# A change to a kernel

A Trainium2 kernel in raw Bass. Each change is traced through the code before it is run; then its result is given, and at the end why.

## The inputs

From the reference program:

~~~python
kernel_name = 'mk_xattn_ffn_d4_seqx_r8_6f2d93'
~~~

The reference program's inputs, by name, type and shape:

~~~text
x: float32 [1, 1024, 128]
ctx_1024: float32 [1, 6404, 128]
mask_BxSxS2_bf1: bool [1, 1024, 6404]
L0_xattn_Wq: float32 [128, 128]
L0_xattn_bq: float32 [128]
L0_xattn_Wk: float32 [128, 128]
L0_xattn_bk: float32 [128]
L0_xattn_Wv: float32 [128, 128]
L0_xattn_bv: float32 [128]
L0_xattn_Wo: float32 [128, 128]
L0_xattn_bo: float32 [128]
L0_ffn_w_gate: float32 [128, 8]
L0_ffn_c_fc: float32 [8, 128, 384]
L0_ffn_c_proj: float32 [8, 192, 128]
L1_xattn_W_q: float32 [128, 128]
L1_xattn_b_q: float32 [128]
L1_xattn_W_k: float32 [128, 128]
L1_xattn_b_k: float32 [128]
L1_xattn_W_v: float32 [128, 128]
L1_xattn_b_v: float32 [128]
L1_xattn_W_out: float32 [128, 128]
L1_xattn_b_out: float32 [128]
L1_ffn_norm_w: float32 [128]
L1_ffn_router_w: float32 [128, 8]
L1_ffn_w1: float32 [8, 128, 256]
L1_ffn_w3: float32 [8, 128, 256]
L1_ffn_w2: float32 [8, 256, 128]
L2_xattn_Wq: float32 [128, 128]
L2_xattn_Wk: float32 [128, 128]
L2_xattn_Wv: float32 [128, 128]
L2_xattn_Wo: float32 [128, 128]
L2_ffn_router_w: float32 [128, 8]
L2_ffn_router_b: float32 [8]
L2_ffn_expert_up: float32 [8, 512, 128]
L2_ffn_expert_down: float32 [8, 128, 512]
L3_xattn_W_q: float32 [128, 128]
L3_xattn_b_q: float32 [128]
L3_xattn_W_k: float32 [128, 128]
L3_xattn_b_k: float32 [128]
L3_xattn_W_v: float32 [128, 128]
L3_xattn_b_v: float32 [128]
L3_xattn_W_o: float32 [128, 128]
L3_xattn_b_o: float32 [128]
L3_ffn_Wr: float32 [8, 128]
L3_ffn_br: float32 [8]
L3_ffn_Wl1: float32 [8, 128, 512]
L3_ffn_bl1: float32 [8, 512]
L3_ffn_Wl2: float32 [8, 256, 128]
L3_ffn_bl2: float32 [8, 128]
L3_ffn_biases_N: float32 [8]
~~~

## The kernel

This version passes the check below. Parts that the changes do not touch are left out, as marked.

~~~python
import math
from collections import deque, namedtuple
from contextlib import ExitStack
import concourse.bass as bass
from concourse import mybir
ALU = mybir.AluOpType
ACT = mybir.ActivationFunctionType
AX = mybir.AxisListType
F32 = mybir.dt.float32
F16 = mybir.dt.float16
U32 = mybir.dt.uint32
U16 = mybir.dt.uint16
U8 = mybir.dt.uint8
I32 = mybir.dt.int32
P = 128
D = 128
T = 1024
NT = T // P
KEYS = 6404
HEADS, DH = 16, 8
HG = 4
NG = HEADS // HG
ROWS = P // HG
STACK = 3 * DH
QB = 512
QT = QB // P
KT = -(-KEYS // P)
CH = 512
NCH = -(-KEYS // CH)
# ... lines 30 to 37 left out
E = 8
# ... lines 39 to 41 left out
PIECES = QT * HG
RING = 6
HALF_QB = QB // 2
CTX_RING = 2
CTX_FIRST = 8
DVE_SPLITS = 4
FIRST_SPLITS = 4
W_RING = 6
W_LEN = 516
H_RING = 4
GELUS = 3
HID_RING = 2 * GELUS
ST = 2 * QB // P + E - 1
# ... lines 55 to 70 stand in the diff
PARTS = len(K_PIECES) + NDIF
FFN = [dict(fs=96, nk=2, gated=True, loops=1, alpha=1.0, beta=0.0),
       dict(fs=128, nk=2, gated=True, loops=2, alpha=1e-9, beta=1.0),
       dict(fs=128, nk=4, gated=False, loops=1, alpha=1.0, beta=0.0),
       dict(fs=128, nk=2, gated=True, loops=1, alpha=0.0, beta=1.0)]
# ... lines 76 to 79 left out
def exp_no(p, kt, half):
    return EXPS * p + 2 * kt + half
def values_of_exp(e):
    return e // EXPS, e % EXPS // 2
def piece_end(i):
    return KEYS if i == len(K_PIECES) - 1 else K_PIECES[i][1] * P
def frees(p, i):
# ... lines 87 to 94 stand in the diff
    return slice(c * CH, c * CH + chunk_of(c))
def difference(i):
# ... lines 97 to 124 stand in the diff
    return 2 if l else FIRST_SPLITS
def split_slot(l, n):
    return n % split_ring(l)
# ... lines 128 to 138 left out
def phase(p):
    return PHASES[p]
# ... lines 141 to 162 left out
def pass_before(u, lp):
    order = [x for v in range(8) for x in passes(v)]
# ... lines 165 to 170 left out
def weights_used(what, key):
    return ("down" if what == "wout" else "agc" if unit(key[0])[0] == 3 else "up"), key
def fetch_before(what, key):
    i = FETCHES.index((what, key))
    return weights_used(*FETCHES[i - W_RING]) if i >= W_RING else None
# ... lines 176 to 182 stand in the diff
def last_use(what, key):
    if what == "kv":
        return "vc" if key[2] else "kc", key[:2]
    if what == "up":
        return "agc" if FFN[unit(key[0])[0]]["gated"] else "upc", key
    return dict(score="exp", dif="relu", max="red", flipmax="finc", oT="norm", oflip="oflipc", oproj="resid", xT="xTc", logit="routea", count="slota",
# ... lines 189 to 191 left out
def in_pairs(s):
    if s.home:
        return s.home == "pair"
    what, key = s.what, s.key
    if what == "up":
        return not by_dve(*key[:2])
    return what in ("score", "dif") or what == "kv" and key[0] < 3 or what == "qproj" and key[0] in (-2, -1, 0, 1, 2, 5)
def raises(s):
    l = s.key[0] // 2 if s.what.startswith("route") else 0
# ... lines 201 to 207 stand in the diff
            "slotc": 4, "slotd": 4, "routed": 3 if l else 5 + unit(s.key[0])[1] if s.what == "routed" else 3, "bqs": 2, "mflag": 2}.get(s.what, 1)
class Order:
    def __init__(self, steps):
        self.steps = steps
        self.count, self.where, self.wslot = {}, {}, {}
        self.pair, self.before_pair = {}, {}
# ... lines 214 to 216 left out
        for s in steps:
# ... lines 218 to 242 left out
            if (s.what, s.key) in held:
                k = held.pop((s.what, s.key))
                idle.append((self.bank[k], (s.what, s.key)))
    @staticmethod
    def more(s):
        if s.what == "kload":
            return 4 * (s.key[1] == len(K_PIECES) - 1)
        return {("wffn", 1): 1, ("wffn", 2): 1, ("wffn", 3): 2}.get((s.what, s.key[0]), 0) - (s.what == "wffn")
# ... lines 251 to 256 stand in the diff
            return f"d_ctx{s.key[1] % ctx_ring(s.key[0])}"
        if s.what in ("xload", "yget"):
            return f"d_{s.what}{s.key[2]}"
        if s.what in ("win", "wout"):
# ... lines 261 to 267 left out
    def sem(self, what, *key):
        return self.where[what, key][:2] if (what, key) in self.where else (None, 0)
    def before(self, what, *key):
        name, n, k = self.where[what, key]
        return n - k
def kv_steps(l):
    out = []
    for c in range(NCH):
# ... lines 276 to 282 stand in the diff
        out += [Step("SP", "kput", (l, n)) for n in new]
    return out
def norm_steps(u, tag):
    out = []
    if tag in ("f", "a"):
        out += [Step("DVE", "sum", (u, tag)), Step("DVE", "mean", (u, tag)), Step("POOL", "center", (u, tag))]
# ... lines 289 to 299 left out
    by = "DVE" if by_dve(u, lp) or l == 3 else "ACT"
# ... lines 301 to 380 left out
    return [s._replace(home="pair") if s.what == "up" else s for s in finish_steps(7)]
HOLD = dict(
    PE=dict(score=0.216, av=0.853, up=0.89, down=0.45, kv=0.858, qproj=0.858, oproj=0.89, logit=0.79, oT=0.39, xT=0.39, gT=0.39, oflip=0.39, bias=0.6, flipmax=0.39,
            cwT=0.34, count=0.5),
    ACT=dict(exp=0.905, relu=0.905, drain=0.48, qsplit=1.33, kc=0.59, rexp=0.14, msum=1.45, gelu=0.5, tanh=0.29),
    DVE=dict(red=0.607, both=0.615, norm=0.21, rden=0.17, fina=0.26, finb=0.11, mean=0.1, routea=0.2, routeb=0.3, routee=0.56, routef=0.34, routeg=0.34,
             routeh=0.33, routej=0.2, routek=0.17, routel=0.3, routec=0.9, routed=0.5, ysum=0.85, bqs=0.27, b2s=0.1, kc=0.67, slota=0.45, slotb=0.45,
             slotc=0.6, slotd=0.6, gatea=0.36, gateb=0.36, yc=0.21, qsplit=1.23),
    POOL=dict(gatea=0.65, gateb=1.45, ksplit=1.82, fill=0.56, zcopy=0.56, var=0.16, rstd=1.0, square=1.0, scale=1.0, center=1.0, win=1.3, wout=1.3,
              scat=5.2, yget=5.2, rexp=0.3),
    SP={})
# ... lines 392 to 395 left out
def steps_before(s):
    w, key = s.what, s.key
# ... lines 398 to 422 left out
    if w == "fill":
        p, = key
# ... lines 425 to 443 stand in the diff
    if w == "wattn":
        return [(x, (2 * (key[0] - 3) + 1, NG - 1)) for x in ("qproj", "qsplit")]
    if w == "wo":
        return [("resid", (2 * (key[0] - 2) + 1,))]
    if w == "wffn":
# ... lines 449 to 455 left out
    last = FFN[l]["loops"] - 1
    if w in ("bvadd", "boadd", "oflip", "oflipc", "oproj", "resid", "zcopy", "zadd"):
        return dict(bvadd=[("norm", (end_of(u),)), ("wo", (l,))], boadd=[("wo", (l,))],
                    oflip=[("xTc", (u - 1, "a")), ("bvadd", (u,)), ("norm", (end_of(u),))], oflipc=[("oflip", key)],
                    oproj=[("oflipc", key), ("wo", (l,))], resid=[("oproj", key), ("boadd", key)], zcopy=[("scale", (u, "f"))],
                    zadd=[("ysum", (u, last, 1))])[w]
# ... lines 462 to 489 left out
    before = pass_before(u, lp)
# ... lines 491 to 524 left out
    def __init__(self, items, at=0):
        self.items, self.at = items, at
# ... lines 527 to 537 left out
class Plan:
    def __init__(self, units):
        self.before = {}
        self.units = units
        self.first, self.last = NG * units[0], NG * units[-1] + NG - 1
        phases = range(self.first, self.last + 1)
        self.after = [p + 1 for p in phases if p + 1 < 32 and softmax(phase(p + 1)[0])]
# ... lines 545 to 579 left out
        self.single, self.both, self.difs = [deque(), deque()], [deque(), deque()], deque()
# ... lines 581 to 600 left out
    def finished(self, s, t):
# ... lines 602 to 605 left out
        if k in self.holds:
            kind, i = self.holds.pop(k)
# ... lines 608 to 611 left out
    def engines(self):
        more = True
        while more:
            more = False
            for e in ("ACT", "DVE", "POOL", "SP"):
                while self.free[e] <= self.t:
# ... lines 618 to 639 left out
                    more = True
# ... lines 641 to 689 left out
        elif 2 in self.ring:
# ... lines 691 to 705 left out
    def lag(self, i):
# ... lines 707 to 712 left out
        p, kt, half = self.scores[0] if self.scores else (self.last + 1, 0, 0)
        return p * KT + kt - self.paced.get((q[0].what, q[0].key), 0)
    def ahead(self):
        if self.p is None or not self.scores:
            return 1.0
        p, kt, half = self.scores[0]
        return self.p - 1 - p + (self.issued + 2 * self.begun) / (self.singles + 2 * len(self.difs) + 2 * self.begun) - (kt + 3) / KT
    def placed_at(self, s):
        if s.what in ("up", "kv", "qproj"):
# ... lines 722 to 730 left out
    def choose(self):
# ... lines 732 to 741 left out
        if self.scores:
            p, kt, half = self.scores[0]
# ... lines 744 to 754 left out
        dif = None
        if self.p is not None and self.difs and not self.both[0] and not self.both[1]:
            d = Step("PE", "dif", (self.p, self.difs[0]))
            used = [self.done.get(x, 1e9) for x in steps_before(Step("ACT", "relu", d.key))[1:] if x in self.todo]
            if self.issued >= self.singles * self.begun // (len(self.difs) + self.begun) and max(used, default=0.0) <= self.t + 0.4 and self.can(d):
                dif = d
        if dif and (score is None or self.prefer_dif()):
            half = DIFS[dif.key[1]][1]
# ... lines 763 to 874 left out
        assert not self.scores and not self.avs and self.p is None and not any(q for x in self.heads.values() for q in x)
# ... lines 876 to 908 left out
def opening_steps():
    out = []
    def queries(u, at):
# ... lines 912 to 914 left out
        for s in finish_steps(u):
            at += gaps[s.what]
            out.append((at, s))
    queries(-2, 0)
    queries(-1, 50)
    out.extend((0 if c < 4 else 1, Step("SP", "ctx", (0, c))) for c in range(CTX_FIRST))
# ... lines 921 to 929 stand in the diff
        out += [(at + 2, Step("SP", "kput", (0, n))) for n in new]
        if c % 2 or c == NCH - 1:
# ... lines 932 to 953 stand in the diff
    def __init__(self, engine, sem):
        self.engine, self.sem, self.seen = engine, sem, {}
    def wait_ge(self, name, n):
        if n > self.seen.get(name, 0):
            self.engine.wait_ge(self.sem[name], n)
            self.seen[name] = n
class Chain:
    def __init__(self, engine, sem, n=0):
        self.engine, self.sem, self.n, self.first = engine, sem, n, n
# ... lines 963 to 969 left out
def build(nc, A, out):
    ctx = ExitStack()
    with ctx:
        def sb(name, shape, dt=F32):
            return ctx.enter_context(nc.sbuf_tensor(name, shape, dt))
        pe, act, dve, pool, sp = nc.tensor, nc.scalar, nc.vector, nc.gpsimd, nc.sync
# ... lines 976 to 985 left out
        K = [sb(n, [P, KW + NDIF * CH], F16) for n in ("KA", "KB")]
        above = sb("above", [P, 2, CH])
        V = [sb("VA", [P, KT, HEADS, VC]), sb("VB", [P, KT, HEADS, VC])]
        ctxc = sb("ctxc", [P, CTX_RING, CH])
        Qst = sb("Qst", [P, NG, T], F16)
        QP = [sb(f"QP{i}", [P, QB], F16) for i in range(3)]
# ... lines 992 to 1008 left out
        Wq = [sb(f"Wq{i}", [P, NG, P]) for i in range(2)]
        Wk = [sb(f"Wk{i}", [P, P]) for i in range(2)]
        Wv = [sb(f"Wv{i}", [P, P]) for i in range(2)]
        bqr = [sb(f"bqr{i}", [P, NG]) for i in range(2)]
        bk = [sb(f"bk{i}", [P, 1]) for i in range(2)]
# ... lines 1014 to 1020 stand in the diff
        normw = sb("normw", [P, D])
        b2 = b2d = normw[0:E, :]
# ... lines 1023 to 1043 left out
        xslot, yslot = (nc.dram_tensor(n, [SLOTS, D], F32, kind="Internal").ap() for n in ("xslot", "yslot"))
        idx = sb("idx", [P, QT, E], U32)
        r1 = sb("r1", [P, 3, QT])
        msum = sb("msum", [P, PIECES])
        mflag = sb("mflag", [P, 2])
        mcount = sb("mcount", [P, 1], I32)
# ... lines 1050 to 1065 left out
        row_u8 = slots[:].bitcast(U8)[:, 0:KEYS]
        vmean = gates[:, 2560:2560 + D]
        bigI = gates[:, 2560 + D:2560 + D + P // 2].bitcast(F16)
        gamma, beta = (cst[:, i:i + 1] for i in range(2))
        LEAST = -3.0e38
# ... lines 1071 to 1077 stand in the diff
        cleared = range(min(h.num for h in sem.values()), max(h.num for h in sem.values()) + 1)
        assert len(cleared) == len(sem)
        d_const = ctx.enter_context(nc.semaphore("d_const"))
        made = ctx.enter_context(nc.semaphore("made"))
        consts = 0
        def rows(h):
            return slice(ROWS * h, ROWS * h + ROWS)
# ... lines 1085 to 1101 left out
        def pair_of(o, what, *key):
            i = 2 * o.pair[what, key]
            return S[:, i:i + 2, :] if i < 4 else MX[:, 0:2, :]
        def bank_of(o, what, *key):
# ... lines 1106 to 1111 stand in the diff
        def values(o, l, c):
            bank, kts = bank_of(o, "kv", l, c, 1), tiles_of(c)
            for part in ([t for t in kts if keys_of(t) == P], [t for t in kts if keys_of(t) < P]):
# ... lines 1115 to 1126 left out
        def tensor(o):
# ... lines 1128 to 1138 left out
            for s in o.of("PE"):
                if s.what == "score":
                    p, kt, half = s.key
                    l, b, g = phase(p)
                    pair_free("score", p, kt, half)
                    pair = pair_of(o, "score", p, kt, half)
# ... lines 1145 to 1149 left out
                    for i, (a, e) in enumerate(K_PIECES):
                        if kt == a:
                            own.wait_ge(*o.sem("kload", p, i))
                    if kt == LAST:
                        own.wait_ge(*o.sem("krows", 1))
                    if kt == LAST:
                        pe.matmul(pair[:, 0, :], Kleft[p % 2][:], QP[p % 3][:], start=True, stop=True).then_inc(sem["score"], 1)
# ... lines 1157 to 1161 left out
                elif s.what == "av":
                    p, kt, i = s.key
                    l, b, g = phase(p)
                    cols = slice(0 if s.home == "whole" else i * HALF_QB, (i + 1) * HALF_QB)
# ... lines 1166 to 1169 left out
                    for h in range(HG):
                        if kt == LAST:
                            v, at = Vleft[l % 2][:, g * HG + h, :], prob[:, e % RING, cols]
                        else:
                            v, at = V[l % 2][:, kt, g * HG + h, :], prob[:, (e + h // 2) % RING, h % 2 * QB + cols.start:h % 2 * QB + cols.stop]
                        last = pe.matmul(AV[ROWS * h:ROWS * h + VC, cols], v, at, start=kt == 0, stop=kt == LAST)
                    last.then_inc(sem["av"], 1)
                elif s.what == "dif":
                    p, d = s.key
                    qt, half, i = DIFS[d]
                    own.wait_ge(*o.sem("krows", p))
# ... lines 1181 to 1191 stand in the diff
                    qt, c, h = ITEMS[i]
                    bank = bank_free("max", p, i)
                    own.wait_ge(*o.sem("fill", p))
                    own.wait_ge(*o.sem("kload", p, c // 2))
                    pe.matmul(bank[:, 0:chunk_of(c)], QP[p % 3][rows(h), qt * P:(qt + 1) * P], K[p % 2][rows(h), chunk(c)],
# ... lines 1197 to 1204 left out
                elif s.what == "mcount":
                    bank = bank_free("mcount")
                    own.wait_ge(*o.sem("mflag"))
                    own.wait_ge(*o.sem("rest", 0))
                    pe.matmul(bank[:, 0:1], ones[:], mflag[:, 1:2], start=True, stop=True).then_inc(sem["bgP"], 1)
# ... lines 1210 to 1228 left out
                    own.wait_ge(*o.sem("wo", l))
# ... lines 1230 to 1246 left out
                    own.wait_ge(*o.sem("wffn", l))
# ... lines 1248 to 1267 left out
                    own.wait_ge(*o.sem("xload", u, lp, i))
# ... lines 1269 to 1276 left out
                    own.wait_ge(*o.sem("win", u, lp, j))
# ... lines 1278 to 1286 left out
                    own.wait_ge(*o.sem("wout", u, lp, j))
# ... lines 1288 to 1304 left out
                    own.wait_ge(*o.sem("wattn", l))
# ... lines 1306 to 1310 left out
                    own.wait_ge(*o.sem("wattn", l))
                    own.wait_ge(*o.sem("ctx", l, c))
# ... lines 1313 to 1324 left out
        def scalar(o):
            own = Waiter(act, sem)
            for s in o.of("ACT"):
                if s.what == "exp":
                    p, kt, half = s.key
                    l = phase(p)[0]
                    e = exp_no(p, kt, half)
                    own.wait_ge(*o.sem("score", p, kt, half))
                    own.wait_ge(*o.sem("av", *values_of_exp(e - RING), 1))
                    pair = pair_of(o, "score", p, kt, half)
# ... lines 1335 to 1338 left out
                elif s.what == "relu":
                    p, d = s.key
                    own.wait_ge(*o.sem("dif", p, d))
                    if dif_before(p, d):
                        q, before = dif_before(p, d)
# ... lines 1344 to 1350 stand in the diff
                    piece = mstage[:, i % 2, 0:MASK_N]
                    act.activation(piece, piece, ACT.Copy, accum_out=msum[:, i:i + 1]).then_inc(sem["bgA"], 1)
                elif s.what == "drain":
# ... lines 1354 to 1356 left out
                    act.activation(oS[:], AV[:], ACT.Copy).then_inc(sem["bgA"], 1)
                elif s.what == "oflipc":
                    own.wait_ge(*o.sem("oflip", *s.key))
                    act.activation(xnT[:], bank_of(o, "oflip", *s.key), ACT.Copy).then_inc(sem["bgA"], 1)
                elif s.what == "xTc":
                    own.wait_ge(*o.sem("xT", *s.key))
                    act.activation(xnT[:], bank_of(o, "xT", *s.key), ACT.Copy).then_inc(sem["bgA"], 1)
                elif s.what == "rexp":
                    own.wait_ge(*o.sem("routeh", *s.key))
                    act.activation(t2[:], t1[:], ACT.Exp).then_inc(sem["bgA"], 1)
                elif s.what == "cwTc":
                    u, lp = s.key
                    own.wait_ge(*o.sem("cwT", u, lp))
                    act.activation(cwT, bank_of(o, "cwT", u, lp)[0:E, :], ACT.Copy).then_inc(sem["bgA"], 1)
                elif s.what == "gTc":
# ... lines 1372 to 1374 left out
                    act.activation(xgT[:, 4 * i * P:4 * i * P + n], bank_of(o, "gT", u, lp, i)[:, 0:n], ACT.Copy).then_inc(sem["bgA"], 1)
                elif s.what == "agc":
# ... lines 1377 to 1380 left out
                    act.activation(ag[0:fs, j % 2, :], bank_of(o, "up", u, lp, j)[0:fs, :], ACT.Copy).then_inc(sem["bgA"], 1)
                elif s.what == "tanh":
# ... lines 1383 to 1386 left out
                    act.activation(tb[0:fs, j % 2, :], ag[0:fs, j % 2, 0:2 * P], ACT.Tanh, scale=0.5).then_inc(sem["bgA"], 1)
                elif s.what == "upc":
# ... lines 1389 to 1391 left out
                    act.activation(hid[:, j % HID_RING, :], bank_of(o, "up", u, lp, j), ACT.Copy).then_inc(sem["bgA"], 1)
                elif s.what == "gelu":
# ... lines 1394 to 1396 left out
                    act.activation(h, h, ACT.Gelu).then_inc(sem["bgA"], 1)
                elif s.what == "qsplit":
# ... lines 1399 to 1402 left out
                    own.wait_ge(*o.sem("bqs", l))
                    act.activation(q16[:, g, :], bank, ACT.Identity, bias=bq[l % 2][:, 1, g:g + 1], scale=gamma)
                    act.activation(q32[:, g, :], bank, ACT.Identity, bias=bq[l % 2][:, 0, g:g + 1], scale=beta).then_inc(sem["bgA"], 1)
                elif s.what == "kc":
# ... lines 1407 to 1413 stand in the diff
                    own.wait_ge(*o.sem("kv", l, c, 1))
                    for dst, src in values(o, l, c):
                        last = act.activation(dst, src, ACT.Copy)
                    last.then_inc(sem["bgA"], 1)
        def vector(o):
            own = Waiter(dve, sem)
            full = [P, QT, E]
            for s in o.of("DVE"):
                if s.what == "red":
                    p, i = s.key
                    qt, c, h = ITEMS[i]
                    own.wait_ge(*o.sem("max", p, i))
                    own.wait_ge(*o.sem("fina", maxima_before(p)))
                    bank, part = bank_of(o, "max", p, i)[:, 0:chunk_of(c)], mpart[:, qt, h, column_of(i):column_of(i) + 1]
                    if not is_both(i):
# ... lines 1429 to 1435 stand in the diff
                    dve.tensor_reduce(mm[:], mpart[:, :, :, DIFS_IN[s.key[0]]:], AX.X, ALU.max).then_inc(sem["bgV"], 1)
                elif s.what == "finb":
                    own.wait_ge(*o.sem("fina", *s.key))
                    own.wait_ge(*o.sem("flipmax", maxima_before(s.key[0])))
                    dve.tensor_scalar(Mx[:, :, :, M_ROW], mm[:], -1.0 / M_SCALE, None, ALU.mult).then_inc(sem["bgV"], 1)
                elif s.what == "finc":
                    p, = s.key
                    own.wait_ge(*o.sem("flipmax", p))
                    dve.tensor_tensor(QP[p % 3][:], QP[p % 3][:], bank_of(o, "flipmax", p), ALU.add).then_inc(sem["red"], 1)
                elif s.what == "mflag":
                    before = o.before("mflag")
                    own.wait_ge(*o.sem("msum", PIECES - 1))
                    dve.tensor_reduce(mflag[:, 0:1], msum[:], AX.X, ALU.min).then_inc(sem["bgV"], 1)
                    dve.wait_ge(sem["bgV"], before + 1)
                    dve.tensor_scalar(mflag[:, 1:2], mflag[:, 0:1], 257.0 * MASK_N, None, ALU.is_ge).then_inc(sem["bgV"], 1)
                elif s.what == "mread":
                    own.wait_ge(*o.sem("mcount"))
                    dve.tensor_copy(mcount[:], bank_of(o, "mcount")[:, 0:1]).then_inc(sem["bgV"], 1)
# ... lines 1454 to 1505 left out
                        own.wait_ge(*o.sem("wffn", l))
# ... lines 1507 to 1560 left out
                elif s.what == "slota":
# ... lines 1562 to 1565 left out
                    more = tmp[:, 0:4 * E].rearrange("p (e i) -> p e i", i=4)
# ... lines 1567 to 1632 left out
                elif s.what == "gateb":
                    u, lp, j = s.key
                    fs = FFN[unit(u)[0]]["fs"]
                    own.wait_ge(*o.sem("gatea", u, lp, j))
                    own.wait_ge(*o.sem("down", u, lp, j - H_RING))
# ... lines 1638 to 1644 stand in the diff
                    own.wait_ge(*o.sem("kc", l, 2 * c + 1 if pair else c))
                    if pair:
                        own.wait_ge(*o.sem("ksplit", l, n - 1))
                        dve.tensor_tensor(k, k, kb32[:, 1, :], ALU.subtract).then_inc(sem["bgV"], 1)
                        before += 1
                        dve.wait_ge(sem["bgV"], before)
                    if n >= FIRST_SPLITS:
                        own.wait_ge(*o.sem("kput", l, n - FIRST_SPLITS))
                    dve.tensor_copy(hi, k).then_inc(sem["bgV"], 1)
                    dve.wait_ge(sem["bgV"], before + 1)
                    dve.tensor_tensor(lo, k, hi, ALU.subtract).then_inc(sem["bgV"], 1)
                elif s.what == "kc":
# ... lines 1657 to 1663 stand in the diff
                    own.wait_ge(*o.sem("kv", l, c, 1))
                    for dst, src in values(o, l, c):
                        last = dve.tensor_copy(dst, src)
# ... lines 1667 to 1688 left out
                elif s.what == "qsplit":
# ... lines 1690 to 1693 left out
                    own.wait_ge(*o.sem("bqs", l))
# ... lines 1695 to 1703 left out
                    own.wait_ge(*o.sem("yget", u, lp, c))
# ... lines 1705 to 1717 left out
                    own.wait_ge(*(o.sem("wattn", l) if l > 1 else o.sem("rest", 0)))
# ... lines 1719 to 1721 left out
                    own.wait_ge(*o.sem("wffn", 3))
                    dve.tensor_scalar(b2d, b2, 2.0, None, ALU.mult).then_inc(sem["bgV"], 1)
        def gpsimd(o):
            own = Waiter(pool, sem)
            full = [P, QT, D]
            for s in o.of("POOL"):
# ... lines 1728 to 1737 left out
                    own.wait_ge(*o.sem("wo", l))
# ... lines 1739 to 1744 left out
                    own.wait_ge(*o.sem("wo", l))
# ... lines 1746 to 1776 left out
                    own.wait_ge(*o.sem("wffn", 1))
# ... lines 1778 to 1793 left out
                            own.wait_ge(*o.sem("xload", *pass_before(u, lp), i))
# ... lines 1795 to 1797 left out
                elif s.what in ("win", "wout"):
# ... lines 1799 to 1805 left out
                    at = bass.IndirectOffsetOnAxis(ap=widx[:, j:j + 1], axis=0)
                    pool.indirect_dma_start(W[:, w, 0:n], None, A[f"{s.what}{unit(u)[0]}"], at).then_inc(sem[f"d_w{w}"], 16)
                elif s.what == "yget":
                    u, lp, c = s.key
                    own.wait_ge(*o.sem("slotc", u, lp))
                    own.wait_ge(*o.sem("yput", u, lp, len(FOURS) - 1))
                    for t in range(QT):
                        at = bass.IndirectOffsetOnAxis(ap=slot[:, QT * c + t:QT * c + t + 1], axis=0)
                        pool.indirect_dma_start(y12[:, QT * c + t, :], None, yslot, at).then_inc(sem[f"d_yget{c}"], 16)
# ... lines 1815 to 1821 left out
                elif s.what == "gateb":
# ... lines 1823 to 1828 left out
                    pool.wait_ge(sem["bgG"], o.before("gateb", u, lp, j) + 1)
# ... lines 1830 to 1833 left out
                elif s.what == "qadd":
                    u, g = s.key
                    own.wait_ge(*o.sem("qsplit", u, g))
# ... lines 1837 to 1843 stand in the diff
                    before = o.before("ksplit", l, n)
                    own.wait_ge(*o.sem("kc", l, 2 * c + 1 if pair else c))
                    if pair:
                        own.wait_ge(*o.sem("ksplit", l, n - 1))
                        pool.tensor_tensor(k, k, kb32[:, 1, 0:w], ALU.subtract).then_inc(sem["bgG"], 1)
# ... lines 1849 to 1855 stand in the diff
                    pool.wait_ge(sem["bgG"], before + 1)
                    pool.tensor_tensor(lo[:, 0:w], k, hi[:, 0:w], ALU.subtract).then_inc(sem["bgG"], 1)
        def wattn(l, done, queue=sp):
            for dst, src in ((bqr, "bq"), (bk, "bk"), (Wk, "Wk"), (Wv, "Wv"), (Wq, "Wq")):
                queue.dma_start(dst[l % 2][:], A[f"{src}{l}"]).then_inc(done, 16)
        def wo(l, done):
            sp.dma_start(Wo[l % 2][:], A[f"Wo{l}"]).then_inc(done, 16)
            sp.dma_start(bvo[l % 2][:], A[f"bvo{l}"].partition_broadcast(P)).then_inc(done, 16)
        def sync(o):
            own = Waiter(sp, sem)
            for s in o.of("SP"):
                if s.what == "kload":
                    p, i = s.key
# ... lines 1869 to 1876 stand in the diff
                        rows_in = slice(ROWS * h, ROWS * h + STACK)
# ... lines 1878 to 1883 stand in the diff
                        sp.dma_start(K[i][ROWS * h + STACK:ROWS * h + ROWS, :], A["krows"]).then_inc(sem["d_krows"], 16)
                elif s.what == "rest":
                    wattn(1, sem["d_rest"])
                    wo(0, sem["d_rest"])
                    for dst, src in ((upper, A["upper"]), (ones, A["ones"])):
                        sp.dma_start(dst[:], src).then_inc(sem["d_rest"], 16)
                    for dst, src in ((iota, A["iota"]), (fours, A["fours"]), (lower, A["lower"]), (tile_no, A["tile_no"])):
                        sp.dma_start(dst[:], src.partition_broadcast(P)).then_inc(sem["d_rest"], 16)
                    sp.dma_start(row_no[:], A["row_no"]).then_inc(sem["d_rest"], 16)
                elif s.what == "mload":
                    i, = s.key
                    if i >= 2:
                        own.wait_ge(*o.sem("msum", i - 2))
                    flat = A["mask"].rearrange("(p r) k -> p (r k)", p=P)
                    sp.dma_start(mstage[:, i % 2, 0:MASK_N].bitcast(U8), flat[:, 2 * i * MASK_N:2 * (i + 1) * MASK_N]).then_inc(
                        sem[f"d_mask{i % 2}"], 16)
                elif s.what == "ctx":
                    l, c = s.key
                    own.wait_ge(*(o.sem("kv", l, c - ctx_ring(l), 1) if c >= ctx_ring(l) else o.sem("kv", l - 1, NCH - 1, 1)))
# ... lines 1903 to 1909 stand in the diff
                    own.wait_ge(*o.sem("ksplit", l, n))
                    for part, src in enumerate((hi, hi, lo)):
                        dst = kst[l % 2, :, :, DH * part:DH * part + DH, cols].rearrange("g h r k -> (g h) r k")
                        sp.dma_start(dst, src[:, 0:w]).then_inc(sem[f"d_kput{split_slot(l, n)}"], 16)
                elif s.what == "xload":
                    u, lp, i = s.key
                    own.wait_ge(*o.sem("scat", u, lp, 1))
                    own.wait_ge(*o.sem("qadd", u - 1, NG - 1))
                    if pass_before(u, lp):
                        own.wait_ge(*o.sem("yput", *pass_before(u, lp), len(FOURS) - 1))
                    four = slice(FOURS[i][0], FOURS[i][-1] + 1)
                    sp.dma_start(xg[:, four, :], xslot.rearrange("(j p) d -> p j d", p=P)[:, four, :]).then_inc(sem[f"d_xload{i}"], 16)
                elif s.what == "yput":
# ... lines 1923 to 1925 left out
                    sp.dma_start(yslot.rearrange("(j p) d -> p j d", p=P)[:, four, :], xg[:, four, :]).then_inc(sem["d_yput"], 16)
                elif s.what == "zero":
                    sp.dma_start(xslot, A["zero"]).then_inc(sem["d_zero"], 16)
                elif s.what == "wattn":
                    l, = s.key
                    own.wait_ge(*o.sem("qproj", 2 * (l - 3) + 1, NG - 1))
                    own.wait_ge(*o.sem("qsplit", 2 * (l - 3) + 1, NG - 1))
                    wattn(l, sem["d_wattn"])
                elif s.what == "wo":
                    l, = s.key
                    own.wait_ge(*o.sem("resid", 2 * (l - 2) + 1))
                    wo(l, sem["d_wo"])
# ... lines 1938 to 1941 left out
                    done = sem["d_wffn"]
# ... lines 1943 to 1952 left out
                    sp.dma_start(out.rearrange("(t p) d -> p t d", p=P)[:, tiles(b), :], xs[:, tiles(b), :]).then_inc(sem["d_out"], 16)
# ... lines 1954 to 1985 left out
                    sp.wait_ge(sem["msum"], t)
# ... lines 1987 to 1991 left out
                dve.tensor_reduce(rowany[:, t:t + 1], row_u8, AX.X, ALU.max).then_inc(sem["msum"], 1)
            dve.wait_ge(sem["msum"], NT)
# ... lines 1994 to 2067 left out
            pe.wait_ge(sem["bgA"], 1)
# ... lines 2069 to 2080 left out
            act.activation(oS[:], AV[:], ACT.Copy).then_inc(sem["bgA"], 1)
# ... lines 2082 to 2095 left out
            last.then_inc(sem["rest"], 1)
# ... lines 2097 to 2099 left out
            dve.wait_ge(sem["rest"], 1)
# ... lines 2101 to 2131 left out
        def clear_left(i):
            rows = 3 + i * (1 + HG)
# ... lines 2134 to 2176 left out
def _layout(i):
# ... lines 2178 to 2190 left out
    for l, (pre, ns) in enumerate(names):
        wq, bq, wk, bk, wv, bv, wo, bo = (np.zeros(D, f) if n == "-" else np.asarray(i[pre + n]) for n in ns.split())
# ... lines 2193 to 2248 left out
~~~

## The check

Each version is built for the chip and then run in the instruction-level simulator with its race detector on. The run must end, and the outputs must be finite and agree with the reference within bounds. A version can fail by a data race, a semaphore race, a deadlock, NaN or inf, wrong values, a read of memory that it has not written, or a refusal by the build. The simulator fills memory that was never written with NaN and refuses most reads of bytes that still belong to an earlier tile.

## Change 1, to the kernel above

~~~diff
--- before.py
+++ after.py
@@ -55,16 +55,20 @@
 SLOTS = ST * P
 FOURS = [range(i, min(i + 4, ST)) for i in range(0, ST, 4)]
 NDIF = 2
+FIRST_DIFS = 6
 KW = KEYS
 HALVES = [[(qt, c, 2 * half + j) for c in range(2 * NDIF, NCH) for qt in range(QT) for j in range(2)] for half in range(2)]
 BOTH = [[(qt, 2 * i + 1, 2 * half + j) for qt in range(QT) for i in range(NDIF) for j in range(2)] for half in range(2)]
 APART = [[(qt, c, 2 * half + j) for c in range(2 * NDIF) for qt in range(QT) for j in range(2)] for half in range(2)]
-ITEMS = HALVES[0] + HALVES[1] + BOTH[0] + BOTH[1] + APART[0] + APART[1]
+MORE = [[(qt, 2 * i + 1, 2 * half + j) for qt in range(QT) for i in range(NDIF, FIRST_DIFS) for j in range(2)] for half in range(2)]
+ITEMS = HALVES[0] + HALVES[1] + BOTH[0] + BOTH[1] + APART[0] + APART[1] + MORE[0] + MORE[1]
 FIRST_BOTH = len(HALVES[0] + HALVES[1])
 FIRST_APART = FIRST_BOTH + len(BOTH[0] + BOTH[1])
-DIFS_IN = [0 if p in (16, 23, 25) else NDIF for p in range(32)]
+FIRST_MORE = FIRST_APART + len(APART[0] + APART[1])
+DIFS_IN = [FIRST_DIFS] + [0 if p in (16, 23, 25) else NDIF for p in range(1, 32)]
 DIFS = [(qt, half, i) for qt in range(QT) for i in range(NDIF) for half in range(2)]
-SPLITS = [x for c in range(NCH) for x in [(c, False)] + [(c // 2, True)] * (c % 2 and c < 2 * NDIF)]
+DIFS += [(qt, half, i) for qt in range(QT) for i in range(NDIF, FIRST_DIFS) for half in range(2)]
+SPLITS = [[x for c in range(NCH) for x in [(c, False)] + [(c // 2, True)] * (c % 2 and c < 2 * n)] for n in (FIRST_DIFS, NDIF, NDIF, NDIF)]
 MASK_N = KEYS * T // P // 2 // PIECES
 assert MASK_N * 2 * PIECES * P == KEYS * T and 257 * MASK_N < 1 << 24
 K_PIECES = [(a, min(a + 8, LAST)) for a in range(0, LAST, 8)]
@@ -87,8 +91,8 @@
     if i == len(K_PIECES) - 1:
         return p, LAST, 0
     return p, 0 if i >= len(K_PIECES) else K_PIECES[i][1] - 1, 1
-def split_of(i):
-    return SPLITS.index((i - len(K_PIECES), True) if i >= len(K_PIECES) else (piece_end(i) // CH - (i < len(K_PIECES) - 1), False))
+def split_of(l, i):
+    return SPLITS[l].index((i - len(K_PIECES), True) if i >= len(K_PIECES) else (piece_end(i) // CH - (i < len(K_PIECES) - 1), False))
 def chunk_of(c):
     return min(CH, KEYS - c * CH)
 def chunk(c):
@@ -97,28 +101,34 @@
     return slice(KW + i * CH, KW + i * CH + CH)
 def both_of(d):
     qt, half, i = DIFS[d]
-    return [ITEMS.index((qt, 2 * i + 1, 2 * half + j)) for j in range(2)]
+    return [ITEMS.index((qt, 2 * i + 1, 2 * half + j), FIRST_BOTH if i < NDIF else FIRST_MORE) for j in range(2)]
 def is_both(i):
-    return FIRST_BOTH <= i < FIRST_APART
+    return FIRST_BOTH <= i < FIRST_APART or i >= FIRST_MORE
 def column_of(i):
     c = ITEMS[i][1]
-    return c if c >= 2 * NDIF else c // 2 + NDIF * (c % 2)
+    return c if c >= 2 * FIRST_DIFS else c // 2 + FIRST_DIFS * (c % 2)
 def difs_of(p):
-    return [d for d in range(len(DIFS)) if DIFS[d][2] < DIFS_IN[p]]
+    difs = [d for d in range(len(DIFS)) if DIFS[d][2] < DIFS_IN[p]]
+    return difs if p else sorted(difs, key=lambda d: (DIFS[d][2], DIFS[d][0], DIFS[d][1]))
 def singles_of(p, half):
     n, apart = len(HALVES[0]), FIRST_APART + half * len(APART[0])
-    return [i for i in range(apart, apart + len(APART[0])) if ITEMS[i][1] >= 2 * DIFS_IN[p]] + list(range(half * n, half * n + n))
+    alone = list(range(apart, apart + len(APART[0]))) + list(range(half * n, half * n + n))
+    return [i for i in alone if ITEMS[i][1] >= 2 * DIFS_IN[p]]
 def items_of(p):
     return singles_of(p, 0) + singles_of(p, 1) + [i for d in difs_of(p) for i in both_of(d)]
+ABOVES = 2
 def dif_before(p, d):
-    before = [x for x in difs_of(p) if x < d]
-    if before:
-        return p, before[-1]
+    order = difs_of(p)
+    at, back = order.index(d), 1 if p else ABOVES
+    if at >= back:
+        return p, order[at - back]
     left = [q for q in range(p) if softmax(phase(q)[0]) and DIFS_IN[q]]
     return (left[-1], difs_of(left[-1])[-1]) if left else None
 ITEM_DIF = {i: d for d in range(len(DIFS)) for i in both_of(d)}
-def split_behind(c):
-    return SPLITS.index((c // 2, True)) if c < 2 * NDIF else SPLITS.index((c, False))
+def split_behind(l, c):
+    return SPLITS[l].index((c // 2, True) if (c // 2, True) in SPLITS[l] else (c, False))
+def first_keys(i):
+    return difference(i) if i < NDIF else chunk(i - NDIF)
 def ctx_ring(l):
     return CTX_RING if l else CTX_FIRST
 def split_ring(l):
@@ -176,7 +186,7 @@
 Step = namedtuple("Step", "eng what key home", defaults=(None,))
 SEM_OF = dict(score="score", av="av", max="mx", flipmax="mx", oT="mx", exp="exp", red="red", finc="red", norm="red")
 GROUP = dict(PE="bgP", ACT="bgA", DVE="bgV", POOL="bgG")
-DMAS = dict(kload=4, ctx=1, win=1, wout=1, scat=4, xload=1, yput=1, yget=4, kput=3, wattn=5, wo=2, wffn=2, out=1, mload=1, krows=4, rest=14, zero=1)
+DMAS = dict(kload=4, kmore=4, ctx=1, win=1, wout=1, scat=4, xload=1, yput=1, yget=4, kput=3, wattn=5, wo=2, wffn=2, out=1, mload=1, krows=4, rest=14, zero=1)
 SIDE = ("max", "flipmax", "oT", "oflip", "oproj", "xT", "logit", "count", "cwT", "gT", "up", "down", "bias", "kv", "qproj", "mcount")
 SIDE_RING = 3
 WIDE = (16, 8), (20, 0)
@@ -201,7 +211,7 @@
     if (s.eng, s.what) == ("POOL", "gateb"):
         return 2
     if s.what == "ksplit":
-        return 3 if SPLITS[s.key[1]][1] else 2
+        return 3 if SPLITS[s.key[0]][s.key[1]][1] else 2
     if s.what == "slota":
         return 4 if s.key[0] == 0 else 3
     return {"routea": 2 if l == 3 else 1, "routef": 2, "routeg": 2, "routeh": 2, "routej": 2, "routek": 2, "routel": 2, "routec": 5, "slotb": 3,
@@ -251,6 +261,8 @@
     def dma_name(self, s):
         if s.what == "kload":
             return f"d_k{PARTS * (s.key[0] % 2) + s.key[1]}"
+        if s.what == "kmore":
+            return f"d_kmore{s.key[0]}"
         if s.what == "mload":
             return f"d_mask{s.key[0] % 2}"
         if s.what == "ctx":
@@ -276,7 +288,7 @@
         out.append(Step("SP", "ctx", (l, c)))
         out.append(Step("PE", "kv", (l, c, 0)))
         out.append(Step("DVE", "kc", (l, c)) if l == 3 else Step("ACT", "kc", (l, c)))
-        new = [n for n, (i, pair) in enumerate(SPLITS) if (2 * i + 1 if pair else i) == c]
+        new = [n for n, (i, pair) in enumerate(SPLITS[l]) if (2 * i + 1 if pair else i) == c]
         out += [Step("POOL", "ksplit", (l, n)) for n in new]
         out.append(Step("PE", "kv", (l, c, 1)))
         out.append(Step("DVE", "vc", (l, c)) if l == 3 else Step("ACT", "vc", (l, c)))
@@ -425,19 +437,20 @@
         return [("score", (p - 3, LAST, 0)), ("qadd", (unit_of(p) - 2, phase(p)[2]))]
     if w == "kload":
         p, i = key
-        l, last = phase(p)[0], split_of(i)
+        l = phase(p)[0]
+        last = split_of(l, i)
         return [("score", frees(p - 2, i)), ("kput", (l, last)), ("kput", (l, max(last - 1, 0)))]
     if w in ("kv", "kc", "vc", "ksplit", "kput", "ctx"):
         l, c = key[:2]
         if w == "kv":
             return [("ctx", (l, c)), ("wattn", (l,)), ("av", (end_of_layer(l - 2), KT - 1, 1))]
         if w == "kc":
-            return [("kv", (l, c, 0)), ("ksplit", (l, split_behind(c - 2)) if c >= 2 else (l - 1, len(SPLITS) - 1))]
+            return [("kv", (l, c, 0)), ("ksplit", (l, split_behind(l, c - 2)) if c >= 2 else (l - 1, len(SPLITS[l - 1]) - 1))]
         if w == "vc":
             return [("kv", (l, c, 1))]
         if w == "ksplit":
-            i, pair = SPLITS[c]
-            return [("kc", (l, 2 * i + 1 if pair else i)), ("ksplit", (l, c - 1)), ("kput", (l, c - 2) if c >= 2 else (l - 1, len(SPLITS) - 1 - c))]
+            i, pair = SPLITS[l][c]
+            return [("kc", (l, 2 * i + 1 if pair else i)), ("ksplit", (l, c - 1)), ("kput", (l, c - 2) if c >= 2 else (l - 1, len(SPLITS[l - 1]) - 1 - c))]
         if w == "kput":
             return [("ksplit", (l, c))]
         return [("kv", (l, c - CTX_RING, 1) if c >= CTX_RING else (l - 1, NCH - 1, 1))]
@@ -921,9 +934,9 @@
     out += [(0.5, Step("SP", "krows", (0,))), (20, Step("SP", "krows", (1,))), (22, Step("SP", "rest", (0,)))]
     for c in range(NCH):
         at = 2.5 + 2.4 * c
-        new = [n for n, (i, pair) in enumerate(SPLITS) if (2 * i + 1 if pair else i) == c]
+        new = [n for n, (i, pair) in enumerate(SPLITS[0]) if (2 * i + 1 if pair else i) == c]
         out += [(at, Step("PE", "kv", (0, c, 0))), (at, Step("ACT", "kc", (0, c)))]
-        out += [(at, Step("DVE" if c < DVE_SPLITS else "POOL", "ksplit", (0, n))) for n in new]
+        out += [(at, Step("DVE" if c < DVE_SPLITS or SPLITS[0][n][1] else "POOL", "ksplit", (0, n))) for n in new]
         out += [(at + 1.1, Step("PE", "kv", (0, c, 1))), (at + 1.1, Step("ACT", "vc", (0, c)))]
         if c + CTX_FIRST < NCH:
             out.append((at + 1.1, Step("SP", "ctx", (0, c + CTX_FIRST))))
@@ -932,22 +945,23 @@
             out.append((at + 5, Step("SP", "kload", (0, c // 2))))
         if c % 2 and c < 2 * NDIF:
             out.append((at + 5, Step("SP", "kload", (0, len(K_PIECES) + c // 2))))
+        elif c % 2 and c < 2 * FIRST_DIFS:
+            out.append((at + 5, Step("SP", "kmore", (c // 2,))))
     out += [(12, Step("POOL", "fill", (0,))), (45, Step("POOL", "fill", (1,)))]
-    out += [(70 + 2 * i, Step("SP", "kload", (1, i))) for i in range(PARTS)]
     for i in range(PIECES):
-        out += [(50 + 4 * i, Step("SP", "mload", (i,))), (54 + 4 * i, Step("ACT", "msum", (i,)))]
-    single = [j for c in range(2 * NDIF, NCH) for j in sorted(range(FIRST_BOTH), key=lambda j: (ITEMS[j][0], ITEMS[j][2])) if ITEMS[j][1] == c]
-    alone, at = 4, 13.0
-    each = len(single) // (len(DIFS) - alone)
-    for d in range(len(DIFS)):
+        out += [(30 + 4 * i, Step("SP", "mload", (i,))), (34 + 4 * i, Step("ACT", "msum", (i,)))]
+    single = sorted(singles_of(0, 0) + singles_of(0, 1), key=lambda j: (ITEMS[j][0], ITEMS[j][2]))
+    at, order = 18.0, difs_of(0)
+    for n, d in enumerate(order):
+        at = max(at, 18.0 + 4.8 * DIFS[d][2])
         out += [(at, Step("PE", "dif", (0, d))), (at, Step("ACT", "relu", (0, d)))]
-        for j in ([] if d < alone else single[each * (d - alone):each * (d - alone + 1)]) + both_of(d):
+        for j in single[max(0, n - len(order) + len(single)):max(0, n - len(order) + len(single) + 1)] + both_of(d):
             out += [(at, Step("PE", "max", (0, j))), (at, Step("DVE", "red", (0, j)))]
-            at += 1.2 if d < alone else 0.62
-    assert each * (len(DIFS) - alone) == len(single)
+            at += 0.65
     out += [(at, Step("DVE", "fina", (0,))), (at, Step("DVE", "finb", (0,))), (at, Step("PE", "flipmax", (0,))), (at, Step("DVE", "finc", (0,)))]
-    out += [(100, Step("DVE", "bqs", (1,))), (100, Step("SP", "zero", (0,)))]
-    out += [(120, Step("DVE", "mflag", ())), (122, Step("PE", "mcount", ())), (124, Step("DVE", "mread", ()))]
+    out += [(at + 0.1 * i if i < 2 else 60 + 2 * i, Step("SP", "kload", (1, i))) for i in range(PARTS)]
+    out += [(90, Step("DVE", "bqs", (1,))), (90, Step("SP", "zero", (0,)))]
+    out += [(97, Step("DVE", "mflag", ())), (98, Step("PE", "mcount", ())), (99, Step("DVE", "mread", ()))]
     out.sort(key=lambda x: x[0])
     return [s for at, s in out]
 class Waiter:
@@ -1014,7 +1028,7 @@
         bq = [sb(f"bq{i}", [P, 2, NG]) for i in range(2)]
         Wo = [sb(f"Wo{i}", [P, D]) for i in range(2)]
         bvo = [sb(f"bvo{i}", [P, 2, D]) for i in range(2)]
-        kst = nc.dram_tensor("kstacks", [2, NG, HG, STACK, KEYS + NDIF * CH], F16, kind="Internal").ap()
+        kst = nc.dram_tensor("kstacks", [2, NG, HG, STACK, KEYS + FIRST_DIFS * CH], F16, kind="Internal").ap()
         W = sb("W", [P, W_RING, W_LEN])
         Wg = sb("Wg", [P, E])
         rbias = sb("rbias", [P, 2, E])
@@ -1071,7 +1085,7 @@
         names = ["score", "exp", "av", "mx", "red", "bgP", "bgA", "bgV", "bgG",
                  *(f"d_k{i}" for i in range(2 * PARTS)), "d_mask0", "d_mask1", *(f"d_ctx{i}" for i in range(CTX_FIRST)), *(f"d_w{i}" for i in range(W_RING)),
                  *(f"d_xload{i}" for i in range(len(FOURS))), "d_scat", "d_yput", "d_yget0", "d_yget1", "d_zero",
-                 *(f"d_kput{i}" for i in range(FIRST_SPLITS)), "d_krows", "d_rest", "d_wattn", "d_wo", "d_wffn", "d_out",
+                 *(f"d_kput{i}" for i in range(FIRST_SPLITS)), *(f"d_kmore{i}" for i in range(NDIF, FIRST_DIFS)), "d_krows", "d_rest", "d_wattn", "d_wo", "d_wffn", "d_out",
                  "dvs", "mtr", "msum",
                  "mload0", "mload1", "mload2", "mload3", "mconv0", "mconv1", "vec", "row", "rest"]
         sem = {n: ctx.enter_context(nc.semaphore("s_" + n)) for n in names}
@@ -1106,6 +1120,9 @@
             if (what, key) in o.pair:
                 return pair_of(o, what, *key)[:, 0, :]
             return MX[:, o.bank[what, key], :]
+        def above_of(p, d):
+            second = p == 0 and difs_of(0).index(d) % ABOVES
+            return W[:].rearrange("p a b -> p (a b)")[:, W_LEN:W_LEN + 2 * CH] if second else above[:].rearrange("p a b -> p (a b)")
         def halves(l, n):
             slot = split_slot(l, n)
             return (hi16[:, slot, :], lo16[:, slot, :]) if slot < 2 else (yb16[:, slot - 2, :], yb16[:, slot, :])
@@ -1181,11 +1198,16 @@
                     pair_free("dif", p, d)
                     pair = pair_of(o, "dif", p, d)
                     own.wait_ge(*o.sem("fill", p))
-                    own.wait_ge(*o.sem("kload", p, len(K_PIECES) + i))
+                    if i < NDIF:
+                        own.wait_ge(*o.sem("kload", p, len(K_PIECES) + i))
+                        keys = K[p % 2][:, difference(i)]
+                    else:
+                        own.wait_ge(*o.sem("krows", 1))
+                        own.wait_ge(*o.sem("kmore", i))
+                        keys = K[1][:, first_keys(i)]
                     for j in range(2):
                         h = 2 * half + j
-                        last = pe.matmul(pair[:, j, :], QP[p % 3][rows(h), qt * P:(qt + 1) * P], K[p % 2][rows(h), difference(i)],
-                                         start=True, stop=True)
+                        last = pe.matmul(pair[:, j, :], QP[p % 3][rows(h), qt * P:(qt + 1) * P], keys[rows(h), :], start=True, stop=True)
                     last.then_inc(sem["bgP"], 1)
                 elif s.what == "max":
                     p, i = s.key
@@ -1344,7 +1366,7 @@
                         for i in both_of(before):
                             own.wait_ge(*o.sem("red", q, i))
                     pair = pair_of(o, "dif", p, d)
-                    act.activation(above[:].rearrange("p a b -> p (a b)"), pair.rearrange("p a b -> p (a b)"), ACT.Relu).then_inc(sem["bgA"], 1)
+                    act.activation(above_of(p, d), pair.rearrange("p a b -> p (a b)"), ACT.Relu).then_inc(sem["bgA"], 1)
                 elif s.what == "msum":
                     i, = s.key
                     own.wait_ge(*o.sem("mload", i))
@@ -1407,7 +1429,7 @@
                     l, c = s.key
                     w = chunk_of(c)
                     own.wait_ge(*o.sem("kv", l, c, 0))
-                    own.wait_ge(*(o.sem("ksplit", l, split_behind(c - 2)) if c >= 2 else o.sem("ksplit", l - 1, len(SPLITS) - 1)))
+                    own.wait_ge(*(o.sem("ksplit", l, split_behind(l, c - 2)) if c >= 2 else o.sem("ksplit", l - 1, len(SPLITS[l - 1]) - 1)))
                     act.activation(kb32[:, c % 2, 0:w], bank_of(o, "kv", l, c, 0)[:, 0:w], ACT.Identity, bias=bk[l % 2][:]).then_inc(sem["bgA"], 1)
                 elif s.what == "vc":
                     l, c = s.key
@@ -1429,7 +1451,7 @@
                         dve.tensor_reduce(part, bank, AX.X, ALU.max).then_inc(sem["red"], 1)
                     else:
                         own.wait_ge(*o.sem("relu", p, ITEM_DIF[i]))
-                        more = above[:, h % 2, :]
+                        more = above_of(p, ITEM_DIF[i])[:, h % 2 * CH:h % 2 * CH + CH]
                         dve.tensor_tensor_reduce(more, bank, more, 1.0, LEAST, ALU.add, ALU.max, part).then_inc(sem["red"], 1)
                 elif s.what == "fina":
                     own.wait_ge(*max(o.sem("red", *s.key, i) for i in items_of(s.key[0])))
@@ -1638,7 +1660,7 @@
                     dve.tensor_tensor(hT[0:fs, j % H_RING, :], ag[0:fs, j % 2, 0:2 * P], ag[0:fs, j % 2, 2 * P:4 * P], ALU.mult).then_inc(sem["bgV"], 1)
                 elif s.what == "ksplit":
                     l, n = s.key
-                    c, pair = SPLITS[n]
+                    c, pair = SPLITS[l][n]
                     hi, lo = halves(l, n)
                     k = kb32[:, 0 if pair else c % 2, :]
                     before = o.before("ksplit", l, n)
@@ -1657,7 +1679,7 @@
                     l, c = s.key
                     w = chunk_of(c)
                     own.wait_ge(*o.sem("kv", l, c, 0))
-                    own.wait_ge(*(o.sem("ksplit", l, split_behind(c - 2)) if c >= 2 else o.sem("ksplit", l - 1, len(SPLITS) - 1)))
+                    own.wait_ge(*(o.sem("ksplit", l, split_behind(l, c - 2)) if c >= 2 else o.sem("ksplit", l - 1, len(SPLITS[l - 1]) - 1)))
                     dve.tensor_scalar(kb32[:, c % 2, 0:w], bank_of(o, "kv", l, c, 0)[:, 0:w], bk[l % 2][:], None, ALU.add).then_inc(sem["bgV"], 1)
                 elif s.what == "vc":
                     l, c = s.key
@@ -1837,7 +1859,7 @@
                     pool.tensor_tensor(Qst[:, g, block(u % 2)], q32[:, g, :], q16[:, g, :], ALU.add).then_inc(sem["bgG"], 1)
                 elif s.what == "ksplit":
                     l, n = s.key
-                    c, pair = SPLITS[n]
+                    c, pair = SPLITS[l][n]
                     hi, lo = halves(l, n)
                     w = CH if pair else chunk_of(c)
                     k = kb32[:, 0 if pair else c % 2, 0:w]
@@ -1849,7 +1871,7 @@
                         before += 1
                         pool.wait_ge(sem["bgG"], before)
                     if l:
-                        own.wait_ge(*(o.sem("kput", l, n - 2) if n >= 2 else o.sem("kput", l - 1, len(SPLITS) - 1 - n)))
+                        own.wait_ge(*(o.sem("kput", l, n - 2) if n >= 2 else o.sem("kput", l - 1, len(SPLITS[l - 1]) - 1 - n)))
                     elif n >= FIRST_SPLITS:
                         own.wait_ge(*o.sem("kput", 0, n - FIRST_SPLITS))
                     pool.tensor_copy(hi[:, 0:w], k).then_inc(sem["bgG"], 1)
@@ -1869,8 +1891,10 @@
                     l, b, g = phase(p)
                     done = sem[f"d_k{PARTS * (p % 2) + i}"]
                     cols = slice(K_PIECES[i][0] * P, piece_end(i)) if i < len(K_PIECES) else difference(i - len(K_PIECES))
-                    last = split_of(i)
+                    last = split_of(l, i)
                     own.wait_ge(*o.sem("score", *frees(p - 2, i)))
+                    if p == 1 and i < 2:
+                        own.wait_ge(*o.sem("dif", 0, difs_of(0)[-1]))
                     own.wait_ge(*o.sem("kput", l, max(last - 1, 0)))
                     own.wait_ge(*o.sem("kput", l, last))
                     for h in range(HG):
@@ -1878,6 +1902,12 @@
                         sp.dma_start(K[p % 2][rows_in, cols], kst[l % 2, g, h, :, cols]).then_inc(done, 16)
                         if i == len(K_PIECES) - 1:
                             sp.dma_start(Kleft[p % 2][rows_in, left(h)], kst[l % 2, g, h, :, KEYS - LEFT:KEYS]).then_inc(done, 16)
+                elif s.what == "kmore":
+                    i, = s.key
+                    own.wait_ge(*o.sem("kput", 0, SPLITS[0].index((i, True))))
+                    cols = slice(KEYS + i * CH, KEYS + i * CH + CH)
+                    for h in range(HG):
+                        sp.dma_start(K[1][ROWS * h:ROWS * h + STACK, first_keys(i)], kst[0, 0, h, :, cols]).then_inc(sem[f"d_kmore{i}"], 16)
                 elif s.what == "krows":
                     i, = s.key
                     for h in range(HG):
@@ -1903,7 +1933,7 @@
                     sp.dma_start(context(l, c)[:, 0:chunk_of(c)], A["ctxT"][:, chunk(c)]).then_inc(sem[f"d_ctx{c % ctx_ring(l)}"], 16)
                 elif s.what == "kput":
                     l, n = s.key
-                    c, pair = SPLITS[n]
+                    c, pair = SPLITS[l][n]
                     hi, lo = halves(l, n)
                     w = CH if pair else chunk_of(c)
                     cols = slice(KEYS + c * CH, KEYS + c * CH + CH) if pair else chunk(c)
~~~

### Trace

1. Hunks in order.
- Constants: FIRST_DIFS = 6, new lists MORE, FIRST_MORE, per-phase DIFS_IN, longer DIFS, and SPLITS per layer.
- `split_of(l, i)`, `both_of`, `is_both`, `column_of`, `difs_of`, `singles_of`, `dif_before` with ABOVES = 2, `split_behind(l, c)`, `first_keys`.
- DMAS and `dma_name` gain `kmore`; `raises` and `kv_steps` index SPLITS by layer; `steps_before` likewise.
- `opening_steps`: late pair splits go to DVE, kmore steps are added, mask steps move to 30, phase 0 maxima are rescheduled, and kload(1, 0..1) comes last.
- `kst` widens; four semaphores d_kmore2..5 are added.
- `above_of`: a second relu buffer in W, elements 516 to 1539.
- PE dif reads K[1] for i >= 2; relu and red use `above_of`.
- kc, ksplit and kput index SPLITS by layer. SP kload(1, 0..1) waits for the last dif; kmore loads K[1].

2. Item arithmetic. KEYS = 6404 gives NCH = 13, KT = 51, LAST = 50 and seven K_PIECES. DIFS has 16 + 32 = 48 entries. For p = 0, `singles_of` keeps only c >= 12, so 8 per half and 16 in all. In the loop, n - 48 + 16 = n - 32: n = 31 gives [0:0], n = 32 gives [0:1], n = 47 gives [15:16]. All 16 are emitted once.

3. Are the reduced columns all written? `column_of` sends odd c to 6 + c//2 and c = 12 to 12. Phase 0 reduces `DIFS_IN[0]:` = 6..12, written by six pairs and chunk 12. With NDIF = 2, columns 2..12 hold chunks 4, 6, 8, 10, the odd chunks and 12, while the skipped 0 and 1 are chunks 0 and 2. With 0, all thirteen are written. `both_of` searches from FIRST_BOTH or FIRST_MORE, so it never finds a HALVES entry and `ITEM_DIF` stays unique.

4. Layer 0 splits run (0,F),(1,F),(0,T),...,(4,F) at 6,(5,F) at 7,(2,T) at 8,...,(10,F) at 15,(11,F) at 16,(5,T) at 17,(12,F) at 18. Pair 8 is on DVE while 6 and 7 are on POOL. Can DVE overwrite kb32[:, 0] while POOL still reads it? DVE waits `o.sem("ksplit", l, n - 1)`, the bgG total through split 7, which also needs split 6's increments. It waits for kc(5), whose bgA total covers kc(4). Both inputs are closed.

5. Next overwrite: kc(0, 6) waits `split_behind(0, 4)` = split 8 on bgV; kc(0, 12) waits `split_behind(0, 10)` = 17. Layer 1's kc(1, 1) writes kb32[:, 1], last read by DVE split 17, but its printed wait names only POOL split 18. Is 17 covered? Split 18 waited for kc(0, 12), which had waited for 17, so what is ordered after 18 is ordered after 17 too.

6. Staging slots in layer 0 are n % 4. DVE and POOL both wait kput(0, n - 4), so increments of different kputs on one d_kput semaphore never overlap. Layer 1 n = 0 uses slot 0, last held by split 16, but its printed wait names kput(0, 18) on slot 2. kload(0, 5) has last = 16 and waits kputs 15 and 16. What orders layer 1's kv after them is in left-out lines. The printed wait of n = 1 names 17, which is slot 1.

7. kmore. kput of pair i writes `KEYS + c * CH` with c = i, and kmore reads the same columns after waiting its kput index. The last column bound is KEYS + 6 * CH, the new width of kst. Four DMAs of 16 give 64, matching DMAS = 4. `first_keys(2..5)` = chunks 0..3 = columns 0..2047 of K[1]; rows 24..31 of each group come from krows(1), which the dif waits for. No unwritten row is contracted.

8. Who overwrites these columns? kload(1, 0) covers 0..1023 and kload(1, 1) covers 1024..2047. Both wait `o.sem("dif", 0, difs_of(0)[-1])`, the i = 5 dif sorted last. The Trainium skill's TensorE page says matmuls complete in program order, so all earlier difs have read. Pieces 2..6 start at 2048, parts 7 and 8 at KW. Closed. Do the extra rows of ordinary chunk columns differ from those of difference columns? The same QP rows meet ordinary krows columns in `max` before finc, so a nonzero term there would also shift maxima. The contents of krows and fill are left out.

9. Order in the opening. kmore(i) stands at 19.5, 24.3, 29.1, 33.9. Each dif advances 1.3, or 1.95 from position 32 on, where a single joins it, so i = 2 starts near 38.8, i = 4 at 59.6, and the end is about 90.8. Singles of chunk 12 begin at 59.6, after kload(0, 6) at 36.3. msum(15) is at 94, before mflag at 97. kload(1, 0) sits at the final `at`, after the last dif. Every wait points backwards in one list, so no cycle appears.

10. relu buffers. Positions 0 and 1 in phase 0 have no predecessor; position 2 waits the reds of position 0, the same buffer by parity. In phase 1 the first relu writes `above`, while the predecessor, position 47, used W. Does that leave position 46 unordered? The printed wait names 47's reds, on semaphore red, increments of the in-order DVE, so what is ordered after them is ordered after 46's too. The red slice `h % 2 * CH` matches the old halves. 1024 fp32 from 516 ends at 1540, inside 3096. ScalarE writing and VectorE reading and writing SBUF are legal.

11. Does anything else live in W elements 516..1539 during the opening? win and wout write slots 1 and 2, on POOL, with `fetch_before` None for the first six. Their own waits are left out. POOL's fill(3) waits score(0, LAST, 0), after finc(0); FFN fetches for unit 0 belong after its attention phases, though that placement is not printed. `context(l, c)` for slots above CTX_RING and the home of mstage are also left out, so an alias with W, or one behind the mask's earlier start at 30, cannot be settled. It is the main uncertainty.

12. Semaphores: about 75 names, under the 256 on the core that the Trainium skill's overview gives, of which some are reserved. SBUF does not grow; kst is DRAM.

13. No printed line yields a fault. The riskiest new access is kmore's use of K[1] columns 0..2047, closed by `if p == 1 and i < 2:` with its dif wait. The W alias is next, with its closing lines unseen. The forecast is a pass, with a race or wrong values through W as the main alternative.

Verdict before the run: it passes the check (chance of passing: 73 in 100).

### Result

The version failed with a semaphore race.

~~~text
SemaphoreRace: SP (I-196) increments semaphore 160:s_d_krows from 64 to 80 and is not ordered after PE (I-468)'s wait for it >= 64, which can be met by SP (I-105) (incremented it to 16), SP (I-106) (incremented it to 32), SP (I-107) (incremented it to 48), SP (I-108) (incremented it to 64) and also by SP (I-106) (incremented it to 32), SP (I-107) (incremented it to 48), SP (I-108) (incremented it to 64) and this update: on hardware the wait may pass after either.
~~~

## Trying a fix

PE (I-468) waits for `s_d_krows` to reach 64, the count of `krows(0)`, whose four DMAs are SP I-105 to I-108. SP I-196 is the first DMA of `krows(1)`. Nothing orders its 16 after that wait or after those four, so it could stand in for I-105.

The only printed wait for that count is the first `dif` of phase 0. It stood at 13.0, and change 1 starts it at `at, order = 18.0, difs_of(0)`, while `krows(1)` stays at 20. Before 20 the latest `kput` is chunk 6's at 18.9. Through its split it follows `kv(0, 6)`, on PE at 16.9: behind the old dif, but ahead of the new one.

A repair must order the two loads. An SP wait for `krows(0)` before `krows(1)` does so whatever the times.

~~~diff
--- before.py
+++ after.py
@@ -1911,4 +1911,5 @@
                 elif s.what == "krows":
                     i, = s.key
+                    own.wait_ge(*o.sem("krows", i - 1))
                     for h in range(HG):
                         sp.dma_start(K[i][ROWS * h + STACK:ROWS * h + ROWS, :], A["krows"]).then_inc(sem["d_krows"], 16)
~~~

For i = 1, SP waits for 64 on `d_krows`, which only all four earlier DMAs can give, so I-196 follows every increment that PE counts. For i = 0, `sem` returns `(None, 0)` and no wait is emitted. The awaited DMAs are issued earlier and need nothing from later steps, so no cycle arises. The remaining risk is a second fault behind this one, likely through the relu buffer in W or the earlier mask loads, whose lines are left out. Chance of passing: 70 in 100.

The patched version passed the check.

The pass confirms that the message is gone and that no second fault shows in the simulator; the patched version was not run on a chip. It is a cure: the second load cannot be issued before the first has landed, so no increment of it can stand in. That I-468 is the first `dif` rests partly on left-out lines. Given up is the freedom to overlap the two loads. The sentence above that a repair must order the two loads is too strict. A semaphore for each load would also do. So would moving `krows(1)` behind chunk 7's `kput` at 21.3, which follows `kv(0, 7)`, on PE at 19.3, and so the first `dif`. Moving `krows(1)` was not run.

## Why change 1 failed

Rule, from the message: a wait must not be satisfiable by different sets of increments. An increment that the wait leaves out, if it could stand in for one that it counts, must come after the wait, or after the increments that it counts. Before the change the first held, through the opening's times.

The rule guards against a hazard of the chip: the Trainium skill's DMA page says that two DMAs in flight sharing a semaphore can pass a wait early. Each destination has 8 partitions, so each DMA runs on at most 8 engines, and SP posts at least 8 of its 16 at once. No printed wait on SP in the failing version counts the increments of `krows(0)`, though the long gap makes a stale read improbable (not run).

The trace in hindsight. Step 9 stopped short. It listed the opening times and concluded "Every wait points backwards in one list, so no cycle appears", which tests for deadlock only. It never asked what the move from 13.0 to 18.0 unordered. Step 7 relied on `krows(1)` for the K[1] rows, and step 12 counted semaphore names, but no step visited `d_krows` as one counter that two loads raise and a wait reads at a partial count. Step 13's "No printed line yields a fault" was therefore false.

The printed lines were enough to suspect the race: `krows` at 0.5 and 20, one name in `then_inc(sem["d_krows"], 16)`, `krows=4` in DMAS, and kput at `at + 2`, which puts chunk 7's at 21.3, too late to help. Step 6 did examine increments on a shared semaphore for kput; the same test on `d_krows` would have found the race. The W alias named as the main uncertainty appears in no message, and the patched version keeps that buffer.

To carry over. When a change moves a wait or an increment in an issue schedule, or a wait between them, take each semaphore that is waited on at a partial count and check that every increment that the wait does not count, and that could stand in for one that it counts, is still ordered after that wait, or after the increments that it counts.
